# A change to a kernel

A Trainium2 kernel in raw Bass. Each change is traced through the code before it is run; then its result is given, and at the end why.

## The inputs

The reference program's inputs, by name, type and shape:

~~~text
x: float32 [8, 1024, 128]
adj: int32 [1024, 1024]
L0_gnn_mlp1_w: float32 [128, 256]
L0_gnn_mlp1_b: float32 [256]
L0_gnn_mlp2_w: float32 [256, 128]
L0_gnn_mlp2_b: float32 [128]
L0_gnn_W_fc: float32 [256, 256]
L0_gnn_a_fc: float32 [512, 1]
L0_gnn_W_hand: float32 [128, 128]
L0_gnn_a_hand: float32 [256, 1]
L1_gnn_wq: float32 [128, 128]
L1_gnn_bq: float32 [128]
L1_gnn_wk: float32 [128, 128]
L1_gnn_bk: float32 [128]
L1_gnn_wv: float32 [128, 128]
L1_gnn_bv: float32 [128]
L1_gnn_wo: float32 [128, 128]
L1_gnn_bo: float32 [128]
~~~

## The kernel

This version passes the check below. Parts that the changes do not touch are left out, as marked.

~~~python
from contextlib import ExitStack
import concourse.bass as bass
from concourse import mybir
ALU = mybir.AluOpType
ACT = mybir.ActivationFunctionType
AX = mybir.AxisListType
F32 = mybir.dt.float32
F16 = mybir.dt.float16
BF16 = mybir.dt.bfloat16
I32 = mybir.dt.int32
P = 128
BANK = 512
ALPHA = 0.2
# ... lines 14 to 16 left out
M_TOP = 60000.0
TINY = 1.0e-30
EPS = 1.0e-5
class Signal:
    def __init__(self, ctx, nc, name, per, first=0):
        self.sem, self.per, self.first = ctx.enter_context(nc.semaphore(name)), per, first
    def at(self, b, n):
        return b * self.per + (n + self.first)
class Fills:
# ... lines 26 to 33 left out
    def index(self, name, k=0):
        return self.first[name] + k
    def emptied(self, n):
        return self.nth[n] + 1
    def count(self, reader):
        return self.reader.count(reader)
def build(nc, x, adj, w1, b1, w2, b2, wfc, wfcT, afc, wh, whT, ah, wqT, bq, wkT, bk, wvT, bv, woT, bo, eye, out):
    B, N, D = x.shape
    NT = N // P
    NC = N // BANK
    TC = BANK // P
    F = w1.shape[1]
    FK = F // P
    H = 4
    HD = D // H
    GW = F + 1
    HW = D + 1
    SCALE = float(HD) ** -0.5
# ... lines 52 to 66 stand in the diff
        def ps(name, shape, dt=F32):
            return ctx.enter_context(nc.psum_tensor(name, shape, dt))
        def signal(name, per=1, first=0):
            return Signal(ctx, nc, name, per, first)
# ... lines 71 to 84 stand in the diff
        b1s = sb("b1s", [P, FK])
        b2s = sb("b2s", [P, 1])
        wqs, wks, wvs, wos = (sb(n, [P, D]) for n in ("wqs", "wks", "wvs", "wos"))
        bqs, bks = sb("bqs", [P, 1]), sb("bks", [P, 1])
# ... lines 89 to 95 stand in the diff
        minus1 = sb("minus1", [P, 1])
        xin = sb("xin", [P, NT, D])
        xT = sb("xT", [P, N])
# ... lines 99 to 108 left out
        uv = sb("uv", [P, 2, NT])
# ... lines 110 to 140 stand in the diff
        s_neg = signal("s_neg")
# ... lines 142 to 144 left out
        s_mtc = signal("s_mtc")
# ... lines 146 to 151 stand in the diff
        s_f2top = signal("s_f2top", 2)
        s_diag = signal("s_diag", 2)
        s_topn = signal("s_topn", 4)
        s_uv = signal("s_uv", 4)
# ... lines 156 to 163 stand in the diff
        s_bc = signal("s_bc", 2)
# ... lines 165 to 196 stand in the diff
            sp.sem_inc(s_out.sem, 1)
            sp.dma_start(pw[:, :, :].bitcast(I32), adj.rearrange("(t p) j -> p t j", p=P)).then_inc(s_adj.sem, 16)
            for dst, src in (
# ... lines 200 to 208 left out
                (bqs[:, :], bq.rearrange("(p o) -> p o", o=1)), (bks[:, :], bk.rearrange("(p o) -> p o", o=1)),
# ... lines 210 to 236 stand in the diff
                stack(b)
                store(b)
            sp.wait_ge(s_out.sem, 16 * B + 1)
        @block.gpsimd
        def _(pool):
            for n, (dst, value) in enumerate(((ones[:, :], 1.0), (hx[:, :, GW:GW + 1], 1.0), (h2x[:, :, HW:HW + 1], 1.0),
                                              (kst[KS:KS + 1, :, :], -1.0), (half[:, :], -0.5))):
# ... lines 244 to 255 stand in the diff
                power(b + 1, stat, s_ln, s_pow)
                power(b, stat2, s_ln2, s_pow2)
            power(B - 1, stat2, s_ln2, s_pow2)
        @block.scalar
        def _(act):
            act.sem_inc(x_act.sem, 1)
            act.sem_inc(f_act.sem, 1)
            for jt in range(NT):
                act.wait_ge(s_mtr.sem, jt + 1)
# ... lines 265 to 275 stand in the diff
                    act.wait_ge(s_p1.sem, s_p1.at(b, NT))
                nc.scalar.activation(uv[:, 0, :], hxt[:, :, 0], ACT.Exp, bias=top[:, 1:2]).then_inc(s_uv.sem, 1)
                nc.scalar.activation(uv[:, 1, :], hxt[:, :, 0], ACT.Exp, bias=top[:, 2:3],
                                     scale=ALPHA).then_inc(s_uv.sem, 1)
            def factors(b, n):
                for c in range(NC):
                    k = XF.emptied(XF.index(("f1", "f12")[n], c))
                    act.wait_ge(x_dve.sem, x_dve.at(b, k))
                    nc.scalar.activation(rrep[:, c * BANK:(c + 1) * BANK], rrep[:, c * BANK:(c + 1) * BANK],
                                         ACT.Exp, scale=1.0 - ALPHA).then_inc(s_r.sem, 1)
# ... lines 286 to 294 stand in the diff
                for hp in range(2):
                    n = 2 * s + hp
                    act.wait_ge(s_full.sem, s_full.at(b, SF.index("st", n) + 1))
                    nc.scalar.activation(pt[:, jt % 2, 2 * hp:2 * hp + 2, :].rearrange("p h c -> p (h c)"),
                                         pss[SF.index("st", n) % 2][:, :], ACT.Exp, scale=SCALE).then_inc(f_act.sem, 1)
            def body(b1, b0):
                if b0 is not None:
# ... lines 302 to 312 left out
                    for jt in range(NT):
                        x_filled(b0, "h", jt)
                        nc.scalar.activation(hx[:, jt, 0:GW], px[XF.index("h", jt) % 2][:, 0:GW],
                                             ACT.Copy).then_inc(x_act.sem, 1)
                if b1 is not None:
                    act.wait_ge(s_full.sem, s_full.at(b1, SF.index("x1T") + 1))
                    nc.scalar.activation(x1T[:, :], pss[SF.index("x1T") % 2][:, :], ACT.Copy).then_inc(f_act.sem, 1)
                if b0 is not None:
# ... lines 321 to 337 stand in the diff
                    if b0 is not None and s == R2_AT:
                        for c in range(NC):
                            x_filled(b0, "r2", c)
                            nc.scalar.activation(r2T[:, c * BANK:(c + 1) * BANK], px[XF.index("r2", c) % 2][:, :],
                                                 ACT.Relu, bias=b2s[:, :],
                                                 accum_out=r2sum[:, c:c + 1]).then_inc(x_act.sem, 1)
                    if b0 is not None and s == H2_AT:
                        for n in range(NT // 2):
                            x_filled(b0, "h2", n)
                            nc.scalar.activation(
                                h2x[:, 2 * n:2 * n + 2, 0:HW],
                                px[XF.index("h2", n) % 2][:, 0:2 * HW].rearrange("p (t f) -> p t f", t=2),
                                ACT.Copy).then_inc(x_act.sem, 1)
# ... lines 351 to 353 left out
                if b1 is not None:
# ... lines 355 to 365 stand in the diff
            body(B - 1, None)
        @block.vector
        def _(dve):
            dve.sem_inc(x_dve.sem, 1)
            dve.sem_inc(f_dve.sem, 1)
# ... lines 371 to 397 left out
            def find_top(b, n, hxt):
                done = XF.emptied(XF.index(("h", "h2")[n], (NT, NT // 2)[n] - 1))
# ... lines 400 to 403 left out
                src = x_filled(b, ("top1", "top2")[n])
                nc.vector.reduce_max(top[:, 0:1], src[:, 0:P], axis=AX.X).then_inc(x_dve.sem, 1)
                dve.wait_ge(x_dve.sem, x_dve.at(b, XF.emptied(XF.index(("top1", "top2")[n]))))
                nc.vector.tensor_scalar(top[:, 1:2], top[:, 0:1], -1.0, None, ALU.mult).then_inc(s_topn.sem, 1)
                nc.vector.tensor_scalar(top[:, 2:3], top[:, 0:1], -ALPHA, None, ALU.mult).then_inc(s_topn.sem, 1)
                for c in range(NC):
# ... lines 410 to 438 stand in the diff
                for jt in range(NT):
                    nc.vector.tensor_scalar(pw[:, jt, :], rrep[:, :], uv[:, 0, jt:jt + 1], uv[:, 1, jt:jt + 1],
                                            ALU.mult, ALU.max).then_inc(s_p1.sem, 1)
            def halves(g):
                return slice(g * NT // 2, (g + 1) * NT // 2)
# ... lines 444 to 463 stand in the diff
                    src = x_filled(b, "zT", n)
                    r = r1T[:, k, c * BANK:(c + 1) * BANK]
                    nc.vector.scalar_tensor_tensor(r, src[:, :], -1.0, r, ALU.add, ALU.add).then_inc(x_dve.sem, 1)
            def gat1_weights(b):
# ... lines 468 to 472 left out
                src = x_filled(b, "hm")
# ... lines 474 to 476 left out
                for jt in range(NT):
                    nc.vector.tensor_scalar(pw[:, jt, :], rrep[:, :], uv[:, 0, jt:jt + 1], uv[:, 1, jt:jt + 1],
                                            ALU.mult, ALU.max).then_inc(s_p2.sem, 1)
                    dve.wait_ge(s_p2.sem, s_p2.at(b, 2 * jt + 1))
                    nc.vector.scalar_tensor_tensor(pw[:, jt, :], maskT[:, jt, :], 0.0, pw[:, jt, :],
# ... lines 482 to 488 stand in the diff
                nc.vector.tensor_scalar(rden[:, tt], src[:, :, D], TINY, None, ALU.max).then_inc(s_den2.sem, 1)
                dve.wait_ge(s_den2.sem, s_den2.at(b, 2 * n + 1))
                nc.vector.reciprocal(rden[:, tt], rden[:, tt]).then_inc(s_den2.sem, 1)
                dve.wait_ge(s_den2.sem, s_den2.at(b, 2 * n + 2))
                nc.vector.tensor_tensor(x2[:, tt, :], src[:, :, 0:D], rden[:, tt].unsqueeze(2).to_broadcast([P, 2, D]),
                                        ALU.mult).then_inc(x_dve.sem, 1)
                dve.wait_ge(x_dve.sem, x_dve.at(b, XF.emptied(XF.index("att2", n))))
                for it in range(2 * n, 2 * n + 2):
                    nc.vector.scalar_tensor_tensor(x2[:, it, :], hmean[:, :], dead[:, it:it + 1], x2[:, it, :],
                                                   ALU.mult, ALU.add).then_inc(s_x2.sem, 1)
            def gat1_min(b):
                dve.wait_ge(s_x2.sem, s_x2.at(b, NT))
                nc.vector.tensor_scalar(e2, x2, 0.0, None, ALU.min).then_inc(s_min.sem, 1)
            def residual1(b):
# ... lines 503 to 508 stand in the diff
                    nc.vector.scalar_tensor_tensor(x2[:, tt, :], src, -1.0, x2[:, tt, :], ALU.add,
                                                   ALU.add).then_inc(x_dve.sem, 1)
                    dve.wait_ge(x_dve.sem, x_dve.at(b, XF.emptied(XF.index("r2n", c))))
                    nc.vector.scalar_tensor_tensor(x2[:, tt, :], x2[:, tt, :], 0.0, xin[:, tt, :], ALU.max,
                                                   ALU.add).then_inc(s_y.sem, 1)
# ... lines 514 to 521 stand in the diff
                                        bvs[:, :].unsqueeze(1).to_broadcast([P, NT, D]),
# ... lines 523 to 562 stand in the diff
                if b0 is not None:
# ... lines 564 to 574 left out
                for n in range(H * NT):
                    if b1 is not None:
                        row_max(b1, n)
                    if b0 is not None:
                        for it in range(att1_through(n - 1) // NT, att1_through(n) // NT):
                            gat0_row(b0, it)
                        if n == H * NT * 3 // 4:
# ... lines 582 to 610 stand in the diff
            body(None, 0)
# ... lines 612 to 615 left out
        def _(pe):
# ... lines 617 to 635 left out
            pe.wait_ge(s_dead.sem, NT + 2 + FK)
            def x_room(b, name, k=0):
# ... lines 638 to 643 stand in the diff
                    pe.wait_ge(x_dve.sem, x_dve.at(b, XF.emptied(n - 2)))
                return px[n % 2]
# ... lines 646 to 661 left out
            def f1_rows(b, n, w, src):
                for c in range(NC):
                    dst = x_room(b, ("f1", "f12")[n], c)
                    for k in range(len(w)):
                        last = nc.tensor.matmul(dst[:, :], w[k], src[k][:, c * BANK:(c + 1) * BANK],
# ... lines 667 to 677 stand in the diff
                        dst = x_room(b, "r1", k * NC + c)
                        emptied_act(b, "xT", c)
                        nc.tensor.matmul(dst[:, :], w1s[:, k * P:(k + 1) * P], xT[:, c * BANK:(c + 1) * BANK],
# ... lines 681 to 688 left out
            def att1(b, first, end):
                for m in range(first, end):
                    it, jt = m // NT, m % NT
                    if jt == 0:
                        x_room(b, "att1", it)
                    if it == 0:
                        pe.wait_ge(s_p1.sem, s_p1.at(b, jt + 1))
                    last = nc.tensor.matmul(px[XF.index("att1", it) % 2][:, 0:GW], pw[:, jt, it * P:(it + 1) * P],
                                            hx[:, jt, 1:GW + 1], start=(jt == 0), stop=(jt == NT - 1))
                    if jt == NT - 1:
                        last.then_inc(x_full.sem, 1)
            def turn_z(b, first, end):
                for n in range(first, end):
                    k, c = n % FK, n // FK
                    dst = x_room(b, "zT", n)
                    pe.wait_ge(s_z.sem, s_z.at(b, c + 1))
                    for t in range(TC):
                        last = nc.tensor.transpose(dst[:, t * P:(t + 1) * P],
                                                   att[:, c * TC + t, k * P:(k + 1) * P], ident[:, :])
                    last.then_inc(x_full.sem, 1)
# ... lines 709 to 711 left out
                    pe.wait_ge(x_dve.sem, x_dve.at(b, XF.emptied(XF.index("zT", FK * (c + 1) - 1))))
# ... lines 713 to 729 left out
            def att2(b, it):
                if it % 2 == 0:
                    x_room(b, "att2", it // 2)
                dst = px[XF.index("att2", it // 2) % 2]
                t = it % 2
                for jt in range(NT):
                    if it == 0:
                        pe.wait_ge(s_p2.sem, s_p2.at(b, 2 * jt + 2))
                    last = nc.tensor.matmul(dst[:, t * HW:(t + 1) * HW], pw[:, jt, it * P:(it + 1) * P],
                                            h2x[:, jt, 1:HW + 1], start=(jt == 0), stop=(jt == NT - 1))
                if t == 1:
                    last.then_inc(x_full.sem, 1)
            def turn_r2(b):
                for c in range(NC):
                    dst = x_room(b, "r2n", c)
                    for t in range(TC):
                        n = c * TC + t
                        last = nc.tensor.transpose(dst[:, t * P:(t + 1) * P], r2T[:, n * P:(n + 1) * P], ident[:, :])
# ... lines 748 to 754 stand in the diff
            def queries_or_keys(b, n, w):
                dst = s_room(b, "q", n)
                pe.wait_ge(f_act.sem, f_act.at(b, SF.emptied(SF.index("x1T"))))
# ... lines 758 to 766 left out
                last.then_inc(s_full.sem, 1)
# ... lines 768 to 773 stand in the diff
                last.then_inc(s_full.sem, 1)
            def turn_max(b):
                pe.wait_ge(f_dve.sem, f_dve.at(b, SF.emptied(SF.index("max", H * NT - 1))))
                nc.tensor.transpose(po[0:H * NT, 0:P], mx[:, :], ident[:, :]).then_inc(s_mxT.sem, 1)
            def scores(b, s):
                c, jt = s // NT, s % NT
                for hp in range(2):
                    dst = s_room(b, "st", 2 * s + hp)
                    for g in range(2):
# ... lines 783 to 785 left out
                        last = nc.tensor.matmul(dst[:, g * BANK:(g + 1) * BANK], identb[:, :],
                                                maskT[:, jt, c * BANK:(c + 1) * BANK], start=False, stop=True)
                    last.then_inc(s_full.sem, 1)
# ... lines 789 to 811 stand in the diff
            def projection(b):
                dst = s_room(b, "onT")
                pe.wait_ge(f_dve.sem, f_dve.at(b, SF.emptied(SF.index("on"))))
# ... lines 815 to 823 left out
            def body(b1, b0):
# ... lines 825 to 832 left out
                if b0 is not None:
                    f1_rows(b0, 0, [wa1[:, k, :] for k in range(FK)], [r1T[:, k, :] for k in range(FK)])
                if b1 is not None:
                    queries_or_keys(b1, 1, wks)
# ... lines 837 to 845 stand in the diff
                    if b0 is not None:
# ... lines 847 to 852 stand in the diff
                        scores(b1, s)
                        if s:
# ... lines 855 to 863 stand in the diff
                            second_h(b0)
                        if s == F2_AT:
# ... lines 866 to 868 left out
                        if s >= ATT2_AT:
                            att2(b0, s - ATT2_AT)
# ... lines 871 to 876 stand in the diff
                    projection(b1)
# ... lines 878 to 881 left out
def kernel(x, adj, L0_gnn_mlp1_w, L0_gnn_mlp1_b, L0_gnn_mlp2_w, L0_gnn_mlp2_b, L0_gnn_W_fc, L0_gnn_a_fc,
# ... lines 883 to 887 left out
    def rows(a):
# ... lines 889 to 912 left out
~~~

## The check

Each version is built for the chip and then run in the instruction-level simulator with its race detector on. The run must end, and the outputs must be finite and agree with the reference within bounds. A version can fail by a data race, a semaphore race, a deadlock, NaN or inf, wrong values, a read of memory that it has not written, or a refusal by the build. The simulator fills memory that was never written with NaN and refuses most reads of bytes that still belong to an earlier tile. The race detector takes semaphore waits and drains, with what follows from them, as order. Queue order serves between TensorE's matmuls and transposes, except in the row-tile case below; on another engine it does not order a compute instruction's write after an earlier compute instruction's read, whatever the distance. It also counts as data races, when nothing orders them, two engines on one PSUM bank and 32-partition quadrant, reads included; two matmuls from different row tiles of one tiling mode into one bank and quadrant; and two Pool instructions in which different Q7 cores both read or both write the same 16 partitions, the cores being counted from each operand's start partition. A wait on an engine's compute instruction covers its earlier compute instructions. Most reads of SBUF or PSUM bytes last written under another tensor's name are refused, padding included.

## Change 1, to the kernel above

~~~diff
--- before.py
+++ after.py
@@ -52,15 +52,18 @@
     KS = 3 * HD
     assert D == P and FK == 2 and NC == 2
     XF = Fills([("xT", NC, "act"), ("r1", FK * NC, "act"), ("h", NT, "act"), ("top1", 1, "dve"),
-                ("f1", NC, "dve"), ("att1", NT, "dve"), ("zT", FK * NC, "dve"), ("r2", NC, "act"),
+                ("f1", NC, "dve"), ("att1", NT, "act"), ("zT", FK * NC, "dve"), ("r2", NC, "act"),
                 ("h2", NT // 2, "act"), ("top2", 1, "dve"), ("f12", NC, "dve"), ("hm", 1, "dve"),
                 ("att2", NT // 2, "dve"), ("r2n", NC, "dve")])
     SF = Fills([("x1T", 1, "act"), ("q", 1, "dve"), ("k", 1, "dve"), ("v", 1, "dve"), ("max", H * NT, "dve"),
                 ("st", NC * NT * 2, "act"), ("on", 1, "dve"), ("onT", 1, "act"), ("proj", 1, "dve")])
-    Z_AT, R2_AT, H2_AT, F2_AT, ATT2_AT = 1, 3, 4, 5, 8
-    AHEAD = 2
+    Z_AT, R2_AT, H2_AT, F2_AT, ATT2_AT = 1, 2, 3, 4, 9
+    AHEAD, BEHIND = 1, 1
     def att1_through(n):
-        return AHEAD * NT + (n + 1) * (NT - AHEAD) * NT // (H * NT)
+        return AHEAD * NT + (n + 1) * (NT - AHEAD - BEHIND) * NT // (H * NT)
+    LN_VAR = NT + 7
+    LN_ALL = LN_VAR + 4 + NT
+    NS = 3
     with ExitStack() as ctx:
         def sb(name, shape, dt=F32):
             return ctx.enter_context(nc.sbuf_tensor(name, shape, dt))
@@ -71,14 +74,11 @@
         ident = sb("ident", [P, P])
         identb = sb("identb", [P, P], BF16)
         ones = sb("ones", [P, P])
-        headsel = sb("headsel", [P, H])
         w1s = sb("w1s", [P, F])
         w2s = sb("w2s", [P, FK, D])
         wfx = sb("wfx", [P, FK, GW])
-        wfTs = sb("wfTs", [P, FK, F])
         wa1 = sb("wa1", [P, FK, P])
         whx = sb("whx", [P, HW])
-        whTs = sb("whTs", [P, D])
         wh1 = sb("wh1", [P, P])
         afs = sb("afs", [P, FK, 2])
         ahs = sb("ahs", [P, 2])
@@ -89,7 +89,6 @@
         bvs, bos = sb("bvs", [P, D]), sb("bos", [P, D])
         mask = sb("mask", [P, NT, N], BF16)
         maskT = sb("maskT", [P, NT, N], BF16)
-        neg = sb("neg", [P, N], BF16)
         rowtop = sb("rowtop", [P, NT])
         dead = sb("dead", [P, NT])
         half = sb("half", [P, NT])
@@ -110,31 +109,39 @@
         rrep = sb("rrep", [P, N])
         pw = sb("pw", [P, NT, N])
         rden = sb("rden", [P, NT])
+        nrden = sb("nrden", [P, NT])
         att = sb("att", [P, NT, F])
         el = sb("el", [P, NT, F])
-        stat = sb("stat", [P, 8, NT])
+        xh = el[:, NT // 2:NT, :].rearrange("p t f -> p (t f)").rearrange("p (t f) -> p t f", t=NT)
+        bn = sb("bn", [P, NT, 6])
+        stat = sb("stat", [P, 10, NT])
         x1 = sb("x1", [P, NT, D])
         x1T = sb("x1T", [P, N])
-        qkhi = sb("qkhi", [P, 2, N], F16)
-        qklo = sb("qklo", [P, 2, N], F16)
+        qp = sb("qp", [P, 2, N], F16)
+        kp = sb("kp", [P, 2, N], F16)
         qst = sb("qst", [KS + 1, H, N], F16)
         kst = sb("kst", [KS + 1, H, N], F16)
         vs = sb("vs", [P, NT, D])
-        junk = sb("junk", [P, N], BF16)
+        sm = sb("sm", [P, NS, N])
         mx = sb("mx", [P, H * NT])
+        mx16 = sb("mx16", [P, H * NT], F16)
+        nb = sb("nb", [P, H * NT])
+        den = sb("den", [P, H * NT])
         mrow = sb("mrow", [H * NT, P], F16)
         pt = sb("pt", [P, 2, H, BANK])
         oT = sb("oT", [P, N])
-        dT = sb("dT", [P, N])
-        sq2 = dT[:, :].rearrange("p (t d) -> p t d", d=D)
-        dn = sb("dn", [P, NT, H])
+        rdn = sb("rdn", [P, H * NT])
         on = sb("on", [P, NT, D])
-        y2 = sb("y2", [P, NT, D])
-        stat2 = sb("stat2", [P, 8, NT])
+        bn2 = sb("bn2", [P, NT, 6])
+        stat2 = sb("stat2", [P, 10, NT])
+        setup = pt[:, :, :, :].rearrange("p a h c -> p (a h c)")
+        wfTs = setup[:, 0:FK * F].rearrange("p (k f) -> p k f", k=FK)
+        whTs = setup[:, FK * F:FK * F + D]
+        neg = setup[:, FK * F + D:FK * F + D + N // 2].bitcast(BF16)
         px = [ps(f"px{n}", [P, BANK]) for n in range(2)]
         pss = [ps(f"pss{n}", [P, N]) for n in range(2)]
         po = ps("po", [P, BANK])
-        pd = ps("pd", [P, BANK])
+        po1 = ps("po1", [P, BANK])
         s_w = signal("s_w")
         s_adj = signal("s_adj")
         s_const = signal("s_const")
@@ -146,6 +153,7 @@
         s_wa = signal("s_wa")
         s_wac = signal("s_wac")
         s_xin = signal("s_xin", 16)
+        s_xh = signal("s_xh", 16)
         x_full = signal("x_full", XF.total)
         x_act = signal("x_act", XF.count("act"), 1)
         x_dve = signal("x_dve", XF.count("dve"), 1)
@@ -156,8 +164,8 @@
         s_r = signal("s_r", 2 * NC)
         s_p1 = signal("s_p1", NT)
         s_p2 = signal("s_p2", 2 * NT)
-        s_rden = signal("s_rden", NT)
-        s_min = signal("s_min", 3)
+        s_rden = signal("s_rden", 2 * NT)
+        s_min = signal("s_min", 1)
         s_e1 = signal("s_e1", 3)
         s_e2 = signal("s_e2", 3)
         s_z = signal("s_z", 3)
@@ -165,32 +173,31 @@
         s_den2 = signal("s_den2", 2 * (NT // 2))
         s_x2 = signal("s_x2", NT)
         s_y = signal("s_y", NC, 1)
-        s_ln = signal("s_ln", 10)
-        s_sq = signal("s_sq", 1)
+        s_ln = signal("s_ln", LN_ALL)
         s_pow = signal("s_pow", 1)
         s_full = signal("s_full", SF.total)
         f_act = signal("f_act", SF.count("act"), 1)
         f_dve = signal("f_dve", SF.count("dve"), 1)
         s_hi = signal("s_hi", 2)
-        s_stq = signal("s_stq", 16 * 3 * H)
-        s_stk = signal("s_stk", 16 * 3 * H)
+        s_stack = [signal(f"s_stack{h}", 16 * 4) for h in range(H)]
         s_go = signal("s_go", H * NT)
+        s_m16 = signal("s_m16", H * NT // 2)
+        s_nb = signal("s_nb", H * NT // 2)
+        s_den = signal("s_den", H * NT)
         s_mxT = signal("s_mxT", 1)
         s_mrow = signal("s_mrow", 1)
         s_mdma = signal("s_mdma", 16)
         s_pv = signal("s_pv", NC * NT, 1)
-        s_oT = signal("s_oT", 2 * NC)
-        s_dn = signal("s_dn", 1)
+        s_oT = signal("s_oT", NC)
         s_dnr = signal("s_dnr", 2)
         s_y2 = signal("s_y2", 1)
-        s_ln2 = signal("s_ln2", 10)
-        s_sq2 = signal("s_sq2", 1)
+        s_ln2 = signal("s_ln2", LN_ALL)
         s_pow2 = signal("s_pow2", 1)
         s_out = signal("s_out", 16, 1)
         x_nat = x.rearrange("b (t p) d -> b p t d", p=P)
         o_nat = out.rearrange("b (t p) d -> b p t d", p=P)
         N_W = 18
-        CONSTS = 7
+        CONSTS = 6
         block = ctx.enter_context(nc.Block())
         @block.sync
         def _(sp):
@@ -210,27 +217,34 @@
                 (bvs[:, :], bv), (bos[:, :], bo),
             ):
                 sp.dma_start(dst, src).then_inc(s_w.sem, 16)
+            def load_head(b):
+                sp.wait_ge(s_z.sem, s_z.at(b - 1, 2))
+                sp.dma_start(xh, x_nat[b]).then_inc(s_xh.sem, 16)
             def load_x(b):
                 sp.wait_ge(s_y.sem, s_y.at(b, 0))
                 sp.dma_start(xin[:, :, :], x_nat[b]).then_inc(s_xin.sem, 16)
             def stack(b):
-                for n, (st, parts, sig) in enumerate(((qst, (qkhi, qklo, qkhi), s_stq),
-                                                      (kst, (qkhi, qkhi, qklo), s_stk))):
-                    sp.wait_ge(f_dve.sem, f_dve.at(b, SF.emptied(SF.index("q", n))))
-                    for g, part in enumerate(parts):
-                        for h in range(H):
-                            sp.dma_start(st[g * HD:(g + 1) * HD, h, :],
-                                         part[h * HD:(h + 1) * HD, n, :]).then_inc(sig.sem, 16)
+                sp.wait_ge(f_dve.sem, f_dve.at(b, SF.emptied(SF.index("k"))))
+                for h in range(H):
+                    rows = slice(h * HD, (h + 1) * HD)
+                    for dst, src in ((qst[0:2 * HD, h, :], qp[rows, :, :]),
+                                     (kst[0:2 * HD, h, :], kp[rows, 0:1, :].to_broadcast([HD, 2, N])),
+                                     (qst[2 * HD:3 * HD, h, :], qp[rows, 0, :]),
+                                     (kst[2 * HD:3 * HD, h, :], kp[rows, 1, :])):
+                        sp.dma_start(dst, src).then_inc(s_stack[h].sem, 16)
                 sp.wait_ge(s_mrow.sem, s_mrow.at(b, 1))
                 sp.dma_start(qst[KS:KS + 1, :, :].rearrange("o h (t c) -> o (h t) c", c=P),
                              mrow[:, :]).then_inc(s_mdma.sem, 16)
             def store(b):
-                sp.wait_ge(s_ln2.sem, s_ln2.at(b, 10))
-                sp.dma_start(o_nat[b], y2[:, :, :]).then_inc(s_out.sem, 16)
+                sp.wait_ge(s_ln2.sem, s_ln2.at(b, LN_ALL))
+                sp.dma_start(o_nat[b], on[:, :, :]).then_inc(s_out.sem, 16)
+            sp.dma_start(xh, x_nat[0]).then_inc(s_xh.sem, 16)
             load_x(0)
+            load_head(1)
             load_x(1)
             with sp.Fori(0, B - 2) as b:
                 stack(b)
+                load_head(b + 2)
                 load_x(b + 2)
                 store(b)
             for b in (B - 2, B - 1):
@@ -244,12 +258,10 @@
                 nc.gpsimd.memset(dst, value).then_inc(s_const.sem, 1)
                 pool.wait_ge(s_const.sem, n + 1)
             pool.wait_ge(s_w.sem, 16 * (N_W + 1))
-            nc.gpsimd.tensor_copy(headsel[:, :], ident[:, 0:P:HD]).then_inc(s_const.sem, 1)
-            pool.wait_ge(s_const.sem, CONSTS - 1)
             nc.gpsimd.tensor_copy(identb[:, :], ident[:, :]).then_inc(s_const.sem, 1)
             pool.wait_ge(s_const.sem, CONSTS)
             def power(b, st, ln, done):
-                pool.wait_ge(ln.sem, ln.at(b, 5))
+                pool.wait_ge(ln.sem, ln.at(b, LN_VAR))
                 nc.gpsimd.tensor_tensor(st[:, 3, :], st[:, 2, :], half[:, :], ALU.pow).then_inc(done.sem, 1)
             power(0, stat, s_ln, s_pow)
             with pool.Fori(0, B - 1) as b:
@@ -265,11 +277,24 @@
                 nc.scalar.activation(maskT[:, jt, :], px[jt % 2][:, :].bitcast(BF16), ACT.Copy).then_inc(s_mtc.sem, 1)
             def x_filled(b, name, k=0):
                 act.wait_ge(x_full.sem, x_full.at(b, XF.index(name, k) + 1))
-            def elus(b, n, part):
-                act.wait_ge(s_min.sem, s_min.at(b, n + 1))
-                nc.scalar.activation(part, part, ACT.Exp).then_inc(s_e1.sem, 1)
+            def elus(b, n, part, sign):
+                nc.scalar.activation(part, part, ACT.Exp, scale=sign).then_inc(s_e1.sem, 1)
                 act.wait_ge(s_e1.sem, s_e1.at(b, n + 1))
                 nc.scalar.activation(part, part, ACT.Exp, bias=minus1[:, :]).then_inc(s_e2.sem, 1)
+            def gat0_row(b, it):
+                src = px[XF.index("att1", it) % 2]
+                act.wait_ge(s_rden.sem, s_rden.at(b, 2 * it + 2))
+                nc.scalar.activation(att[:, it, :], src[:, 0:F], ACT.Relu, scale=rden[:, it:it + 1])
+                nc.scalar.activation(el[:, it, :], src[:, 0:F], ACT.Relu,
+                                     scale=nrden[:, it:it + 1]).then_inc(x_act.sem, 1)
+                if it % (NT // 2) == NT // 2 - 1:
+                    g = it // (NT // 2)
+                    act.wait_ge(x_act.sem, x_act.at(b, XF.emptied(XF.index("att1", it))))
+                    elus(b, g, el[:, g * NT // 2:(g + 1) * NT // 2, :], -1.0)
+            def row_sum(b, n):
+                act.wait_ge(s_nb.sem, s_nb.at(b, n // 2 + 1))
+                nc.scalar.activation(sm[:, n % NS, :], sm[:, n % NS, :], ACT.Exp, bias=nb[:, n:n + 1], scale=SCALE,
+                                     accum_out=den[:, n:n + 1]).then_inc(s_den.sem, 1)
             def powers(b, n, hxt):
                 act.wait_ge(s_topn.sem, s_topn.at(b, 2 * n + 2))
                 if n == 1:
@@ -286,9 +311,6 @@
             act.wait_ge(s_w.sem, 16 * (N_W + 1))
             act.wait_ge(s_const.sem, CONSTS)
             act.wait_ge(s_wac.sem, 4)
-            def square(b, ln, done, dst, src):
-                act.wait_ge(ln.sem, ln.at(b, 3))
-                nc.scalar.activation(dst, src, ACT.Square).then_inc(done.sem, 1)
             def exps(b, s):
                 jt = s % NT
                 act.wait_ge(s_pv.sem, s_pv.at(b, max(s - 1, 0)))
@@ -321,17 +343,27 @@
                     powers(b0, 0, hx)
                 if b1 is not None:
                     act.wait_ge(s_full.sem, s_full.at(b1, SF.index("q") + 1))
-                    nc.scalar.activation(qkhi[:, 0, :], pss[SF.index("q") % 2][:, :], ACT.Identity,
+                    nc.scalar.activation(qp[:, 0, :], pss[SF.index("q") % 2][:, :], ACT.Identity,
                                          bias=bqs[:, :]).then_inc(s_hi.sem, 1)
                 if b0 is not None:
                     factors(b0, 0)
                 if b1 is not None:
                     act.wait_ge(s_full.sem, s_full.at(b1, SF.index("k") + 1))
-                    nc.scalar.activation(qkhi[:, 1, :], pss[SF.index("k") % 2][:, :], ACT.Identity,
+                    nc.scalar.activation(kp[:, 0, :], pss[SF.index("k") % 2][:, :], ACT.Identity,
                                          bias=bks[:, :]).then_inc(s_hi.sem, 1)
                 if b0 is not None:
-                    for n in range(2):
-                        elus(b0, n, el[:, n * NT // 2:(n + 1) * NT // 2, :])
+                    for it in range(AHEAD):
+                        gat0_row(b0, it)
+                for n in range(H * NT):
+                    if b1 is not None and n % 2 == 1:
+                        row_sum(b1, n - 1)
+                        row_sum(b1, n)
+                    if b0 is not None:
+                        for it in range(att1_through(n - 1) // NT, att1_through(n) // NT):
+                            gat0_row(b0, it)
+                if b0 is not None:
+                    for it in range(NT - BEHIND, NT):
+                        gat0_row(b0, it)
                 for s in range(NC * NT):
                     if b1 is not None:
                         exps(b1, s)
@@ -355,11 +387,8 @@
                     act.wait_ge(s_full.sem, s_full.at(b1, SF.index("onT") + 1))
                     nc.scalar.activation(oT[:, :], pss[SF.index("onT") % 2][:, :], ACT.Copy).then_inc(f_act.sem, 1)
                 if b0 is not None:
-                    elus(b0, 2, el[:, 0:NT // 2, :])
-                    square(b0, s_ln, s_sq, el[:, 0:NT // 2, :].rearrange("p t f -> p (t f)"),
-                           att[:, NT // 2:NT, :].rearrange("p t f -> p (t f)"))
-                if b1 is not None:
-                    square(b1, s_ln2, s_sq2, dT[:, :], on[:, :, :].rearrange("p t f -> p (t f)"))
+                    act.wait_ge(s_min.sem, s_min.at(b0, 1))
+                    elus(b0, 2, el[:, 0:NT // 2, :], 1.0)
             body(None, 0)
             with act.Fori(0, B - 1) as b:
                 body(b, b + 1)
@@ -410,29 +439,33 @@
                     src = x_filled(b, ("f1", "f12")[n], c)
                     nc.vector.tensor_scalar(rrep[:, c * BANK:(c + 1) * BANK], src[:, :], top[:, 0:1], R_TOP,
                                             ALU.add, ALU.min).then_inc(x_dve.sem, 1)
-            def norm_first(b, ln, sq_done, y, yc, sq, st):
-                nc.vector.reduce_sum(st[:, 0, :], y, axis=AX.X).then_inc(ln.sem, 1)
-                dve.wait_ge(ln.sem, ln.at(b, 1))
-                nc.vector.tensor_scalar(st[:, 1, :], st[:, 0, :], 1.0 / D, None, ALU.mult).then_inc(ln.sem, 1)
-                dve.wait_ge(ln.sem, ln.at(b, 2))
-                nc.vector.tensor_tensor(yc, y, st[:, 1, :].unsqueeze(2).to_broadcast([P, NT, D]),
-                                        ALU.subtract).then_inc(ln.sem, 1)
-                dve.wait_ge(sq_done.sem, sq_done.at(b, 1))
-                nc.vector.reduce_sum(st[:, 0, :], sq, axis=AX.X).then_inc(ln.sem, 1)
-                dve.wait_ge(ln.sem, ln.at(b, 4))
-                nc.vector.tensor_scalar(st[:, 2, :], st[:, 0, :], 1.0 / D, EPS, ALU.mult, ALU.add).then_inc(ln.sem, 1)
-            def norm_second(b, ln, pow_done, yc, st, res):
+            def norm_first(b, ln, y, bn, st):
+                for it in range(NT):
+                    nc.vector.bn_stats(bn[:, it, :], y[:, it, :]).then_inc(ln.sem, 1)
+                dve.wait_ge(ln.sem, ln.at(b, NT))
+                nc.vector.tensor_tensor(st[:, 0, :], bn[:, :, 1], bn[:, :, 4], ALU.add).then_inc(ln.sem, 1)
+                nc.vector.tensor_tensor(st[:, 1, :], bn[:, :, 1], bn[:, :, 4], ALU.subtract).then_inc(ln.sem, 1)
+                nc.vector.tensor_tensor(st[:, 4, :], bn[:, :, 2], bn[:, :, 5], ALU.add).then_inc(ln.sem, 1)
+                dve.wait_ge(ln.sem, ln.at(b, NT + 3))
+                nc.vector.tensor_scalar(st[:, 8, :], st[:, 0, :], 0.5, None, ALU.mult).then_inc(ln.sem, 1)
+                nc.vector.tensor_scalar(st[:, 5, :], st[:, 4, :], 1.0 / D, EPS, ALU.mult, ALU.add).then_inc(ln.sem, 1)
+                nc.vector.scalar_tensor_tensor(st[:, 6, :], st[:, 1, :], 0.25, st[:, 1, :], ALU.mult,
+                                               ALU.mult).then_inc(ln.sem, 1)
+                dve.wait_ge(ln.sem, ln.at(b, NT + 6))
+                nc.vector.tensor_tensor(st[:, 2, :], st[:, 5, :], st[:, 6, :], ALU.add).then_inc(ln.sem, 1)
+            def norm_second(b, ln, pow_done, y, st, res):
                 dve.wait_ge(pow_done.sem, pow_done.at(b, 1))
                 nc.vector.tensor_tensor(st[:, 4, :], st[:, 3, :], st[:, 3, :], ALU.mult).then_inc(ln.sem, 1)
-                dve.wait_ge(ln.sem, ln.at(b, 6))
+                dve.wait_ge(ln.sem, ln.at(b, LN_VAR + 1))
                 nc.vector.tensor_tensor(st[:, 5, :], st[:, 4, :], st[:, 2, :], ALU.mult).then_inc(ln.sem, 1)
-                dve.wait_ge(ln.sem, ln.at(b, 7))
+                dve.wait_ge(ln.sem, ln.at(b, LN_VAR + 2))
                 nc.vector.tensor_scalar(st[:, 6, :], st[:, 5, :], -0.5, 1.5, ALU.mult, ALU.add).then_inc(ln.sem, 1)
-                dve.wait_ge(ln.sem, ln.at(b, 8))
+                dve.wait_ge(ln.sem, ln.at(b, LN_VAR + 3))
                 nc.vector.tensor_tensor(st[:, 7, :], st[:, 3, :], st[:, 6, :], ALU.mult).then_inc(ln.sem, 1)
-                dve.wait_ge(ln.sem, ln.at(b, 9))
-                nc.vector.tensor_tensor(res, yc, st[:, 7, :].unsqueeze(2).to_broadcast([P, NT, D]),
-                                        ALU.mult).then_inc(ln.sem, 1)
+                dve.wait_ge(ln.sem, ln.at(b, LN_VAR + 4))
+                for it in range(NT):
+                    nc.vector.tensor_scalar(res[:, it, :], y[:, it, :], st[:, 8, it:it + 1], st[:, 7, it:it + 1],
+                                            ALU.subtract, ALU.mult).then_inc(ln.sem, 1)
             def gat0_weights(b):
                 dve.wait_ge(s_uv.sem, s_uv.at(b, 2))
                 dve.wait_ge(s_r.sem, s_r.at(b, NC))
@@ -444,20 +477,13 @@
             def gat0_row(b, it):
                 src = x_filled(b, "att1", it)
                 nc.vector.reciprocal(rden[:, it:it + 1], src[:, F:F + 1]).then_inc(s_rden.sem, 1)
-                dve.wait_ge(s_rden.sem, s_rden.at(b, it + 1))
-                nc.vector.tensor_scalar(att[:, it, :], src[:, 0:F], rden[:, it:it + 1], None,
-                                        ALU.mult).then_inc(x_dve.sem, 1)
-                if it % (NT // 2) == NT // 2 - 1:
-                    part = halves(it // (NT // 2))
-                    dve.wait_ge(x_dve.sem, x_dve.at(b, XF.emptied(XF.index("att1", it))))
-                    nc.vector.tensor_scalar(el[:, part, :], att[:, part, :], 0.0, None, ALU.min).then_inc(s_min.sem, 1)
+                dve.wait_ge(s_rden.sem, s_rden.at(b, 2 * it + 1))
+                nc.vector.tensor_scalar(nrden[:, it:it + 1], rden[:, it:it + 1], -1.0, None,
+                                        ALU.mult).then_inc(s_rden.sem, 1)
             def gat0_elu(b, g):
                 part = halves(g)
                 dve.wait_ge(s_e2.sem, s_e2.at(b, g + 1))
-                nc.vector.scalar_tensor_tensor(
-                    att[:, part, :].rearrange("p t f -> p (t f)"),
-                    att[:, part, :].rearrange("p t f -> p (t f)"), 0.0,
-                    el[:, part, :].rearrange("p t f -> p (t f)"), ALU.max, ALU.add).then_inc(s_z.sem, 1)
+                nc.vector.tensor_tensor(att[:, part, :], att[:, part, :], el[:, part, :], ALU.add).then_inc(s_z.sem, 1)
             def residual0(b):
                 for n in range(FK * NC):
                     k, c = n % FK, n // FK
@@ -482,7 +508,6 @@
                                                    ALU.is_ge, ALU.mult).then_inc(s_p2.sem, 1)
             x2 = att[:, 0:NT // 2, :].rearrange("p t f -> p (t f)").rearrange("p (t f) -> p t f", t=NT)
             e2 = el[:, 0:NT // 2, :].rearrange("p t f -> p (t f)").rearrange("p (t f) -> p t f", t=NT)
-            yc = att[:, NT // 2:NT, :].rearrange("p t f -> p (t f)").rearrange("p (t f) -> p t f", t=NT)
             def gat1_rows(b, n):
                 tt = slice(2 * n, 2 * n + 2)
                 src = x_filled(b, "att2", n)[:, 0:2 * HW].rearrange("p (t f) -> p t f", t=2)
@@ -503,6 +528,7 @@
                 dve.wait_ge(s_e2.sem, s_e2.at(b, 3))
                 nc.vector.scalar_tensor_tensor(x2, x2, 0.0, e2, ALU.max, ALU.add).then_inc(s_z.sem, 1)
                 dve.wait_ge(s_z.sem, s_z.at(b, 3))
+                dve.wait_ge(s_xin.sem, s_xin.at(b, 16))
                 for c in range(NC):
                     src = x_filled(b, "r2n", c)[:, :].rearrange("p (t f) -> p t f", f=D)
                     tt = slice(c * TC, (c + 1) * TC)
@@ -514,8 +540,9 @@
                 dve.wait_ge(s_y.sem, s_y.at(b, NC))
             def low_half(b, n, bias):
                 dve.wait_ge(s_hi.sem, s_hi.at(b, n + 1))
-                nc.vector.scalar_tensor_tensor(qklo[:, n, :], pss[SF.index("q", n) % 2][:, :], bias[:, :],
-                                               qkhi[:, n, :], ALU.add, ALU.subtract).then_inc(f_dve.sem, 1)
+                pair = (qp, kp)[n]
+                nc.vector.scalar_tensor_tensor(pair[:, 1, :], pss[SF.index("q", n) % 2][:, :], bias[:, :],
+                                               pair[:, 0, :], ALU.add, ALU.subtract).then_inc(f_dve.sem, 1)
             def values(b):
                 dve.wait_ge(s_full.sem, s_full.at(b, SF.index("v") + 1))
                 nc.vector.tensor_tensor(vs[:, :, :], pss[SF.index("v") % 2][:, :].rearrange("p (t f) -> p t f", f=D),
@@ -523,40 +550,46 @@
                                         ALU.add).then_inc(f_dve.sem, 1)
             def row_max(b, n):
                 m = SF.index("max", n)
-                dve.wait_ge(f_dve.sem, f_dve.at(b, SF.emptied(m) - 1))
+                if n >= NS:
+                    dve.wait_ge(s_den.sem, s_den.at(b, n - NS + 1))
                 dve.wait_ge(s_full.sem, s_full.at(b, m + 1))
                 dve.sem_inc(s_go.sem, 1)
-                nc.vector.tensor_tensor_reduce(out=junk[:, :], in0=pss[m % 2][:, :], in1=mask[:, n % NT, :],
+                nc.vector.tensor_tensor_reduce(out=sm[:, n % NS, :], in0=pss[m % 2][:, :], in1=mask[:, n % NT, :],
                                                scale=1.0, scalar=-3.0e38, op0=ALU.add, op1=ALU.max,
                                                accum_out=mx[:, n:n + 1]).then_inc(f_dve.sem, 1)
+                if n % 2 == 1:
+                    two = slice(n - 1, n + 1)
+                    dve.wait_ge(f_dve.sem, f_dve.at(b, SF.emptied(m)))
+                    nc.vector.tensor_scalar(mx16[:, two], mx[:, two], -M_TOP, M_TOP, ALU.max,
+                                            ALU.min).then_inc(s_m16.sem, 1)
+                    dve.wait_ge(s_m16.sem, s_m16.at(b, n // 2 + 1))
+                    nc.vector.tensor_scalar(nb[:, two], mx16[:, two], -SCALE, None, ALU.mult).then_inc(s_nb.sem, 1)
             def max_row(b):
                 dve.wait_ge(s_mxT.sem, s_mxT.at(b, 1))
                 nc.vector.tensor_scalar(mrow[:, :], po[0:H * NT, 0:P], -M_TOP, M_TOP, ALU.max,
                                         ALU.min).then_inc(s_mrow.sem, 1)
             def accumulated(b, c):
-                cc = slice(c * BANK, (c + 1) * BANK)
                 dve.wait_ge(s_pv.sem, s_pv.at(b, (c + 1) * NT))
-                nc.vector.tensor_copy(oT[:, cc], po[:, :]).then_inc(s_oT.sem, 1)
-                nc.vector.tensor_copy(dT[:, cc], pd[:, :]).then_inc(s_oT.sem, 1)
+                nc.vector.tensor_copy(oT[:, c * BANK:(c + 1) * BANK], (po, po1)[c][:, :]).then_inc(s_oT.sem, 1)
+            def denominators(b):
+                dve.wait_ge(s_den.sem, s_den.at(b, H * NT))
+                nc.vector.tensor_scalar(rdn[:, :], den[:, :], TINY, None, ALU.max).then_inc(s_dnr.sem, 1)
+                dve.wait_ge(s_dnr.sem, s_dnr.at(b, 1))
+                nc.vector.reciprocal(rdn[:, :], rdn[:, :]).then_inc(s_dnr.sem, 1)
             def divided(b):
-                dve.wait_ge(s_dn.sem, s_dn.at(b, 1))
-                nc.vector.tensor_scalar(dn[:, :, :], pd[:, 0:NT * H].rearrange("p (t h) -> p t h", h=H), TINY, None,
-                                        ALU.max).then_inc(s_dnr.sem, 1)
-                dve.wait_ge(s_dnr.sem, s_dnr.at(b, 1))
-                nc.vector.reciprocal(dn[:, :, :], dn[:, :, :]).then_inc(s_dnr.sem, 1)
                 dve.wait_ge(s_dnr.sem, s_dnr.at(b, 2))
                 dve.wait_ge(s_full.sem, s_full.at(b, SF.index("on") + 1))
-                nc.vector.tensor_tensor(on[:, :, :].rearrange("p t (h d) -> p (t h) d", h=H),
-                                        pss[SF.index("on") % 2][:, :].rearrange("p (g d) -> p g d", d=HD),
-                                        dn[:, :, :].rearrange("p t h -> p (t h)").unsqueeze(2)
-                                        .to_broadcast([P, NT * H, HD]), ALU.mult).then_inc(f_dve.sem, 1)
+                dve.wait_ge(s_out.sem, s_out.at(b, 0))
+                nc.vector.tensor_tensor(on[:, :, :].rearrange("p t (h d) -> p t h d", h=H),
+                                        pss[SF.index("on") % 2][:, :].rearrange("p (t h d) -> p t h d", h=H, d=HD),
+                                        rdn[:, :].rearrange("p (h t) -> p t h", h=H).unsqueeze(3)
+                                        .to_broadcast([P, NT, H, HD]), ALU.mult).then_inc(f_dve.sem, 1)
             def residual2(b):
                 dve.wait_ge(s_full.sem, s_full.at(b, SF.index("proj") + 1))
-                dve.wait_ge(s_out.sem, s_out.at(b, 0))
-                nc.vector.tensor_tensor(y2[:, :, :], pss[SF.index("proj") % 2][:, :].rearrange("p (t f) -> p t f", f=D),
+                nc.vector.tensor_tensor(on[:, :, :], pss[SF.index("proj") % 2][:, :].rearrange("p (t f) -> p t f", f=D),
                                         x1[:, :, :], ALU.add).then_inc(f_dve.sem, 1)
                 dve.wait_ge(f_dve.sem, f_dve.at(b, SF.count("dve")))
-                nc.vector.tensor_tensor(y2[:, :, :], y2[:, :, :], bos[:, :].unsqueeze(1).to_broadcast([P, NT, D]),
+                nc.vector.tensor_tensor(on[:, :, :], on[:, :, :], bos[:, :].unsqueeze(1).to_broadcast([P, NT, D]),
                                         ALU.add).then_inc(s_y2.sem, 1)
                 dve.wait_ge(s_y2.sem, s_y2.at(b, 1))
             def body(b1, b0):
@@ -582,29 +615,35 @@
                             gat0_elu(b0, 0)
                 if b1 is not None:
                     max_row(b1)
-                if b0 is not None:
+                    denominators(b1)
+                if b0 is not None:
+                    for it in range(NT - BEHIND, NT):
+                        gat0_row(b0, it)
                     gat0_elu(b0, 1)
                     residual0(b0)
                     gat1_weights(b0)
-                for c in range(NC):
-                    if b1 is not None:
-                        accumulated(b1, c)
-                    if b0 is not None and c < NC - 1:
-                        for n in range(NT // 2):
-                            gat1_rows(b0, n)
-                        gat1_min(b0)
+                if b1 is not None:
+                    accumulated(b1, 0)
+                if b0 is not None:
+                    for n in range(NT // 2 - 1):
+                        gat1_rows(b0, n)
+                if b1 is not None:
+                    accumulated(b1, 1)
+                if b0 is not None:
+                    gat1_rows(b0, NT // 2 - 1)
+                    gat1_min(b0)
                 if b1 is not None:
                     divided(b1)
                 if b0 is not None:
                     residual1(b0)
-                    norm_first(b0, s_ln, s_sq, x2, yc, e2, stat)
+                    norm_first(b0, s_ln, x2, bn, stat)
                 if b1 is not None:
                     residual2(b1)
                 if b0 is not None:
-                    norm_second(b0, s_ln, s_pow, yc, stat, x1[:, :, :])
-                if b1 is not None:
-                    norm_first(b1, s_ln2, s_sq2, y2[:, :, :], on[:, :, :], sq2, stat2)
-                    norm_second(b1, s_ln2, s_pow2, on[:, :, :], stat2, y2[:, :, :])
+                    norm_second(b0, s_ln, s_pow, x2, stat, x1)
+                if b1 is not None:
+                    norm_first(b1, s_ln2, on, bn2, stat2)
+                    norm_second(b1, s_ln2, s_pow2, on, stat2, on)
             dve.wait_ge(s_w.sem, 16 * (N_W + 1))
             dve.wait_ge(s_const.sem, CONSTS)
             dve.wait_ge(s_dead.sem, NT + 2 + FK)
@@ -638,6 +677,7 @@
                 n = XF.index(name, k)
                 if n < 2:
                     pe.wait_ge(x_act.sem, x_act.at(b, 0))
+                    pe.wait_ge(x_dve.sem, x_dve.at(b, 0))
                 elif XF.reader[n - 2] == "act":
                     pe.wait_ge(x_act.sem, x_act.at(b, XF.emptied(n - 2)))
                 else:
@@ -667,11 +707,11 @@
                                                 start=(k == 0), stop=(k == len(w) - 1))
                     last.then_inc(x_full.sem, 1)
             def first_mlp(b):
-                pe.wait_ge(s_xin.sem, s_xin.at(b, 16))
+                pe.wait_ge(s_xh.sem, s_xh.at(b, 16))
                 for c in range(NC):
                     dst = x_room(b, "xT", c)
                     for t in range(TC):
-                        last = nc.tensor.transpose(dst[:, t * P:(t + 1) * P], xin[:, c * TC + t, :], ident[:, :])
+                        last = nc.tensor.transpose(dst[:, t * P:(t + 1) * P], xh[:, c * TC + t, :], ident[:, :])
                     last.then_inc(x_full.sem, 1)
                 for k in range(FK):
                     for c in range(NC):
@@ -748,7 +788,7 @@
                     last.then_inc(x_full.sem, 1)
             def turn_x1(b):
                 dst = s_room(b, "x1T")
-                pe.wait_ge(s_ln.sem, s_ln.at(b, 10))
+                pe.wait_ge(s_ln.sem, s_ln.at(b, LN_ALL))
                 for t in range(NT):
                     last = nc.tensor.transpose(dst[:, t * P:(t + 1) * P], x1[:, t, :], ident[:, :])
                 last.then_inc(s_full.sem, 1)
@@ -768,6 +808,8 @@
             def row_scores(b, n):
                 h, it = n // NT, n % NT
                 dst = s_room(b, "max", n)
+                if it == 0:
+                    pe.wait_ge(s_stack[h].sem, s_stack[h].at(b, 16 * 4))
                 for c in range(NC):
                     last = nc.tensor.matmul(dst[:, c * BANK:(c + 1) * BANK], qst[0:KS, h, it * P:(it + 1) * P],
                                             kst[0:KS, h, c * BANK:(c + 1) * BANK], start=True, stop=True)
@@ -789,23 +831,14 @@
             def products(b, s):
                 c, jt = s // NT, s % NT
                 pe.wait_ge(f_act.sem, f_act.at(b, SF.emptied(SF.index("st", 2 * s + 1))))
-                if c > 0 and jt == 0:
-                    pe.wait_ge(s_oT.sem, s_oT.at(b, 2 * c))
                 for h in range(H):
-                    nc.tensor.matmul(po[h * HD:(h + 1) * HD, :], vs[:, jt, h * HD:(h + 1) * HD],
-                                     pt[:, jt % 2, h, :], start=(jt == 0), stop=(jt == NT - 1),
-                                     tile_position=(0, h * HD))
-                for h in range(H):
-                    last = nc.tensor.matmul(pd[h * HD:(h + 1) * HD, :], ones[:, 0:HD], pt[:, jt % 2, h, :],
-                                            start=(jt == 0), stop=(jt == NT - 1), tile_position=(0, h * HD))
+                    last = nc.tensor.matmul((po, po1)[c][h * HD:(h + 1) * HD, :], vs[:, jt, h * HD:(h + 1) * HD],
+                                            pt[:, jt % 2, h, :], start=(jt == 0), stop=(jt == NT - 1),
+                                            tile_position=(0, h * HD))
                 last.then_inc(s_pv.sem, 1)
             def heads_out(b):
-                pe.wait_ge(s_oT.sem, s_oT.at(b, 2 * NC))
-                for it in range(NT):
-                    last = nc.tensor.matmul(pd[:, it * H:(it + 1) * H], dT[:, it * P:(it + 1) * P], headsel[:, :],
-                                            start=True, stop=True)
-                last.then_inc(s_dn.sem, 1)
                 dst = s_room(b, "on")
+                pe.wait_ge(s_oT.sem, s_oT.at(b, NC))
                 for it in range(NT):
                     last = nc.tensor.transpose(dst[:, it * P:(it + 1) * P], oT[:, it * P:(it + 1) * P], ident[:, :])
                 last.then_inc(s_full.sem, 1)
@@ -837,9 +870,6 @@
                     values(b1)
                 if b0 is not None:
                     att1(b0, 0, AHEAD * NT)
-                if b1 is not None:
-                    pe.wait_ge(s_stq.sem, s_stq.at(b1, 16 * 3 * H))
-                    pe.wait_ge(s_stk.sem, s_stk.at(b1, 16 * 3 * H))
                 for n in range(H * NT):
                     if b1 is not None:
                         row_scores(b1, n)
@@ -847,6 +877,9 @@
                         att1(b0, att1_through(n - 1), att1_through(n))
                 if b1 is not None:
                     turn_max(b1)
+                if b0 is not None:
+                    att1(b0, (NT - BEHIND) * NT, NT * NT)
+                if b1 is not None:
                     pe.wait_ge(s_mdma.sem, s_mdma.at(b1, 16))
                 for s in range(NC * NT):
                     if b1 is not None:
@@ -855,9 +888,7 @@
                             products(b1, s - 1)
                     if b0 is not None:
                         if s == Z_AT:
-                            turn_z(b0, 0, FK)
-                        if s == Z_AT + 1:
-                            turn_z(b0, FK, FK * NC)
+                            turn_z(b0, 0, FK * NC)
                         if s == R2_AT:
                             second_mlp(b0)
                         if s == H2_AT:
@@ -871,6 +902,8 @@
                 if b1 is not None:
                     products(b1, NC * NT - 1)
                 if b0 is not None:
+                    for it in range(NC * NT - ATT2_AT, NT):
+                        att2(b0, it)
                     turn_r2(b0)
                 if b1 is not None:
                     heads_out(b1)
~~~

### Trace

1. The diff in order.
- `XF`: `att1` reader becomes act. `R2_AT`, `H2_AT`, `F2_AT`, `ATT2_AT` are 2, 3, 4, 9; `AHEAD, BEHIND = 1, 1`.
- Storage: `xh` in the upper half of `el`; `wfTs`, `whTs`, `neg` inside `pt`; `sm`, `mx16`, `nb`, `den`, `rdn`, `nrden`, `bn`, `bn2` are new; `junk`, `dT`, `y2`, `headsel` go; `pd` becomes `po1`.
- Semaphores: `s_xh`, `s_stack[h]`, `s_m16`, `s_nb`, `s_den` are new; `s_rden`, `s_min`, `s_oT`, `s_ln`, `s_ln2` change count.
- SP: `load_head`, four stack DMAs per head, store from `on`. Pool: one constant fewer.
- ACT: `gat0_row`, `row_sum`. DVE: `bn_stats` norm, short `gat0_row`, `row_max` into `sm`, `denominators`.
- PE: second wait in `x_room`, `xh` source, per-head waits, `po`/`po1`, last `att1` and `att2` rows moved.

2. Shapes. NC=2 gives N=1024, NT=8; F=256, D=128. `xh` covers 4*256 = 1024 floats = 8*128. The setup views of `pt` end at 512+128+512 = 1152 of 4096 floats. PSUM: `px` 2, `pss` 4, `po`, `po1` = 8 banks. SBUF: about 15 KiB leaves and about 13 KiB comes, so space does not grow.

3. Could `pt` be overwritten while setup data is needed? The first `exps` is in the first body with a `b1`, after PE and DVE have left setup and `body(None, 0)`; its `s_full` wait descends from both. The views carry the name `pt`.

4. `xh`. `load_head(b)` waits `s_z.at(b-1, 2)`, the end of `gat0_elu(b-1,1)`, the last reader of the upper `el`. PE waits `s_xh.at(b,16)`. ACT overwrites rows 4..7 of `el` only after `s_rden`, which descends from `x_full` of att1, after the `xh` transposes. SP order: xh0, x0, xh1 (z of batch 0), x1, then stack(b), head(b+2), x(b+2), store(b). Body (b,b+1) emits z and y of b+1 without needing store(b), so no cycle. `xin` is now read by DVE, which gained `dve.wait_ge(s_xin.sem, s_xin.at(b, 16))`.

5. att1 banks. DVE reads column F, then writes `nrden` with increment 2*it+2; ACT waits `s_rden.at(b, 2 * it + 2)` before reading the bank. Its second Relu increments `x_act`, the refill's wait. The two engines never share the bank unordered. zT 0 and 1 follow att1 6 and 7, so `x_room` picks `x_act`. Act order xT, r1, h, att1, r2, h2 matches the issue order. Formerly the first fill waited only on `x_act`; `x_dve.at(b, 0)` now covers r2n directly.

6. ACT writes `att[:, it, :]` where x2 of the previous batch lay. DVE's `norm_second` read precedes `s_rden` of this batch, and a wait covers earlier instructions. Value: relu(z), relu(-z), then Exp with scale -1 gives exp(min(z,0)); `el` plus `att` equals the former expression. `x_act` and `s_e1` waits order the in-place Exps.

7. Pacing. `att1_through(-1)` = 8, through(31) = 8+32*48//32 = 56, so row 7 remains and all three engines add it after the loop. DVE's rows before the loop are in left-out lines. Row 3 completes at n=15, before `gat0_elu(b0,0)` at n=24. PE issues `turn_max` before row 7, DVE `max_row` and `denominators` before row 7; `s_den` reaches 32 in ACT's loop, before ACT's row 7. No cycle.

8. `sm` with three slots. n=3 waits `s_den` 1: row_sum(0), released by `s_nb` 1 made at n=1. n=5 waits 3: row_sum(2), released at n=3. n=31 waits 29: row_sum(28), released at n=29. The next batch's n=0..2 follow DVE's own wait for 32. For odd n, the removed wait left `row_max(n-1)` unconfirmed when `s_go` is raised. Does a PE wait lean on that? Any `s_go` consumer would be in left-out lines, as `s_room` is, and the printed lines show no dependence on it. Data in `sm`, `mx`, `mx16` and `nb` are covered by `f_dve`, `s_m16`, `s_nb`.

9. Stack. Source (p,a,n) lands on partition 2p+a: q gives hi, lo interleaved; k gives hi, hi. Rows 64..95 give q hi and k lo. The sum is hi*hi + lo*hi + hi*lo, as before. Both operands step partitions only in dim 0, which the Trainium skill's DMA page requires. Four DMAs give 64, and `row_scores` waits `at(b,64)` at each head. All are awaited before f_dve k of the next batch can release the next set, so no partial counts mix.

10. Denominator. `den` column n = h*8+it, read as `(h t) -> p t h`; the fp16 maximum in `nb` matches the one in `mrow`. `divided` uses three free dims after the partition, within the 3-D patterns that the Trainium skill's DVE scalar operand page names for that form. `on` is overwritten in `residual2` after proj is full, past PE's transposes; the previous store is awaited by `s_out.at(b, 0)` = 16b+1.

11. `po`/`po1`. `turn_max` uses `po`; products start after `s_mdma`, which follows `max_row`'s read. c=1 writes `po1` while DVE reads `po`. Next batch's reuse follows PE's `s_oT.at(b, NC)`. Tiles all have row position 0.

12. att2: s=9..15 issue rows 0..6, row 7 after the loop. Row 4 at s=13 needs fill 0 emptied; DVE is past `accumulated(b1,0)`, needing `s_pv` of products(7) at s=8. `accumulated(b1,1)` follows fill 2; PE issues products(15) before row 7. `turn_r2` chunk 1 needs fill 3 emptied, which DVE does after that. No cycle.

13. Norm. Counts: 8, +3, +3, +1 = 15 = `LN_VAR`; +4, +8 = 27 = `LN_ALL`. With halves of 64 elements, variance is (M2e+M2o)/128 + (me-mo)²/4, matching 0.25 if fields 2 and 5 are count times variance; the Trainium skill does not give the layout. `st[:, 4:7]` reuse follows waits NT+6, +1, +2. `x1` is overwritten after `residual2` waited `s_y2`. `st[:, 8]` of the next batch follows `s_ln.at(b, NT)`.

14. Pool: five memsets plus `identb` = 6 = `CONSTS`.

15. No fault is found. The riskiest new access is ACT's read of the att1 bank beside DVE's reciprocal, closed by `act.wait_ge(s_rden.sem, s_rden.at(b, 2 * it + 2))`. Residual doubt lies in a possible unseen `s_go` use and the `bn_stats` layout. The forecast is a pass.

Verdict before the run: it passes the check (chance of passing: 77 in 100).

### Result

The version passed the check.

## Why change 1 passed

A near version failed with a data race:

~~~text
PsumBankConflict: PSUM bank conflict (core 0): DVE READ(px1) and the earlier PE WRITE(px1) both use PSUM bank 1, partitions 0-31, and nothing orders them: the earlier instruction is PE instruction #280 and engine DVE is only synchronized with PE instructions through #266.
Prior Instruction I-2710 :  PE Matmult wait:S[x_act]>=R[PE_tmp_2706] out=[dt.float32@px1_set:[[512, 128], [1, 512]]] in=[dt.float32@xT_set+512:[[1024, 128], [1, 512]], dt.float32@w1s_set:[[256, 128], [1, 128]]] start_tensor_calc=True stop_tensor_calc=True tile_size=(128, 128) tile_position=(0, 0)  update:S[x_full]++1
[cut]
~~~

From that version to this one:

~~~diff
--- before.py
+++ after.py
@@ -678,4 +678,5 @@
                 if n < 2:
                     pe.wait_ge(x_act.sem, x_act.at(b, 0))
+                    pe.wait_ge(x_dve.sem, x_dve.at(b, 0))
                 elif XF.reader[n - 2] == "act":
                     pe.wait_ge(x_act.sem, x_act.at(b, XF.emptied(n - 2)))
~~~

The weakest place is the batch boundary on `px`. `XF` totals 45 fills; the last two, r2n 0 and 1, are indices 43 and 44, in `px1` and `px0`, and DVE reads them in `residual1`. Before the change, `first_mlp` waited `s_xin.at(b, 16)`, and `load_x` issued that load after `s_y.at(b, 0)`, which follows those reads. That chain protected both banks.

Now `first_mlp` waits on `s_xh`, whose load follows only `s_z.at(b - 1, 2)`, ahead of the r2n reads. `x_act.at(b, 0)` covers ACT's fills, the last being h2. The added `pe.wait_ge(x_dve.sem, x_dve.at(b, 0))` restores the order.

The near version lacks just that line. Its message names a PE write of `px1` from `xT_set+512` and `w1s_set`: r1 with k=0, c=1, index 3. That is the next batch's r1 against the previous batch's r2n 0 read. The message does not name the DVE instruction, but the missing wait orders only earlier batches' DVE reads, and PE's fill of r2n 0 had already waited for the DVE read of `px1` before it. DVE was synchronized with PE only through #266, the write being #280.

The deciding rule, one PSUM bank and quadrant never touched unordered by two engines, comes from the message and from the Trainium skill's PSUM page. The new line's sufficiency is the code's. A chip run is not run.

The trace in hindsight. Step 5 decided it, with `x_dve.at(b, 0)` "now covers r2n directly". It has one false phrase: "Formerly the first fill waited only on `x_act`". `first_mlp` also waited `s_xin.at(b, 16)`, reaching DVE's reads through `s_y`; so the step missed that moving to `s_xh` made the new wait necessary. Step 4's "`xin` is now read by DVE" is true but misleads if taken as a new read: `residual1` already read `xin` in the unchanged `ALU.max` line; what is new is DVE's own wait, since PE's was moved.

Step 15 ranked another bank access as riskiest. The pass settles both its doubts for this simulator run. Step 8 rested on left-out lines, as did step 7 for DVE's rows before the loop; step 13 left the statistics layout open.

To carry over. When an early load replaces a buffer whose wait opened a batch, trace what the old wait also ordered, here the previous batch's last PSUM reads by DVE, and find the line that now orders them.
